# A change to a kernel

A Trainium2 kernel in raw Bass. Each change is traced through the code before it is run; then its result is given, and at the end why.

## The inputs

From the reference program:

~~~python
kernel_name = 'mk_perceiver_d1_seqx_r2_522e7c'
~~~

The reference program's inputs, by name, type and shape:

~~~text
x: float32 [1, 256, 512]
ctx_1024: float32 [1, 25088, 512]
L0_xattn_Wq: float32 [512, 512]
L0_xattn_Wk: float32 [512, 512]
L0_xattn_Wv: float32 [512, 512]
L0_xattn_gq: float32 [32]
L0_xattn_bq: float32 [32]
L0_xattn_gk: float32 [32]
L0_xattn_bk: float32 [32]
L0_xattn_Wp: float32 [512, 512]
L0_xattn_bp: float32 [512]
L0_attn_qkv_w: float32 [512, 1536]
L0_attn_qkv_b: float32 [1536]
L0_attn_out_w: float32 [512, 512]
L0_attn_out_b: float32 [512]
L0_ffn_ln_g: float32 [512]
L0_ffn_ln_b: float32 [512]
L0_ffn_router_w: float32 [512, 8]
L0_ffn_up_W: float32 [8, 512, 2048]
L0_ffn_up_b: float32 [8, 2048]
L0_ffn_down_W: float32 [8, 2048, 512]
L0_ffn_down_b: float32 [8, 512]
L0_ffn_spec0_W: float32 [2, 2048, 2048]
L0_ffn_spec0_b: float32 [2, 2048]
L0_ffn_ln0_g: float32 [2, 2048]
L0_ffn_ln0_b: float32 [2, 2048]
L0_ffn_spec1a_W: float32 [2, 2048, 1024]
L0_ffn_spec1a_b: float32 [2, 1024]
L0_ffn_spec1b_W: float32 [2, 1024, 2048]
L0_ffn_spec1b_b: float32 [2, 2048]
L0_ffn_ln1_g: float32 [2, 2048]
L0_ffn_ln1_b: float32 [2, 2048]
L0_ffn_spec2_W: float32 [2, 2048, 2048]
L0_ffn_spec2_b: float32 [2, 2048]
~~~

## The kernel

This version passes the check below. Parts that the changes do not touch are left out, as marked.

~~~python
from contextlib import ExitStack
import concourse.bass as bass
from concourse import mybir
TOK, C, H, D = 256, 512, 16, 32
NK = 25088
P = 128
TT, CT = TOK // P, C // P
KT = NK // P
HG = P // D
DR = D - 1
CR = H * DR
NG = H // HG
F, E, HALVES = 2048, 8, 2
FT = F // P
UNIT = 3
# ... lines 16 to 47 left out
SPREAD = 1.0 / (D - D ** 0.5)
# ... lines 49 to 76 left out
def perceiver_block(nc, a, out, NKT=KT):
    f32, f32r = mybir.dt.float32, mybir.dt.float32r
    ALU, ACT, AX = mybir.AluOpType, mybir.ActivationFunctionType, mybir.AxisListType.X
    last_unit = (NKT - 1) // UNIT
    life = ExitStack()
    with life:
        def sb(name, shape, dt=f32, scope=life):
            return scope.enter_context(nc.sbuf_tensor(name, shape, dt))
        def ps(name, shape, scope):
            return scope.enter_context(nc.psum_tensor(name, shape, f32))
# ... lines 87 to 89 left out
        def once(name):
            if name not in named:
                named[name] = sem(name)
            return named[name]
        setup = ExitStack()
        wq = sb("wq", [P, CT, C], f32, setup)
# ... lines 96 to 109 stand in the diff
            if i == WR // 2:
                late_slots = ExitStack()
                qkv_w = sb("qkv_w", [P, CT, 3 * C], f32, late_slots)
                wp = sb("wp", [P, CT, C], f32, late_slots)
# ... lines 114 to 118 left out
        kt_hi, kt_lo = [sb("kt_hi2", [P, NG, P], f32r, lent)], [sb("kt_lo2", [P, NG, P], f32r, lent)]
# ... lines 120 to 122 left out
        o_sum = sb("o_sum", [P, NG, TOK])
        x = sb("x_rows", [P, TT, C])
        xn = sb("x_norm", [P, TT, C])
        ident = sb("ident", [P, P])
        neg_half = sb("neg_half", [P, 1])
        stat = sb("stat", [P, 4, 32])
# ... lines 129 to 141 left out
        wk_hi = sb("wk_hi", [P, CT, CR], f32r, attn)
        wk_lo = sb("wk_lo", [P, CT, CR], f32r, attn)
        wv_hi = sb("wv_hi", [P, CT, C], f32r, attn)
        wv_lo = sb("wv_lo", [P, CT, C], f32r, attn)
        q_hi = sb("q_hi", [P, NG, TOK], f32r, attn)
        q_lo = sb("q_lo", [P, NG, TOK], f32r, attn)
        k_c = sb("k_centred", [P, H, DR], f32, attn)
        k_sq = sb("k_sq", [P, H, DR], f32, attn)
        k_var = sb("k_var", [P, 3, H], f32, attn)
# ... lines 151 to 157 left out
        kv_ps = ps("kv_ps", [P, 2, C], psum_a)
        s_ps = ps("s_ps", [P, 6, 2, TOK], psum_a)
# ... lines 160 to 163 left out
        qk_t = sb("qk_t", [P, 2, NG, TOK], f32, mid)
        first_scores = sb("first_scores", [P, HG, NG, P], f32, mid)
        later_scores = sb("later_scores", [P, HG, NG, P], f32, mid)
        mid_t = sb("mid_t", [P, CT, TOK], f32, mid)
        causal = sb("causal", [P, P], f32, mid)
        ones = sb("ones", [P, P], f32, mid)
        norm = sb("norm", [P, TT, H], f32, mid)
# ... lines 171 to 183 left out
        hid = {n: (sb(f"{n}_hi", [P, FT, TOK], f32r, ffn), sb(f"{n}_lo", [P, FT, TOK], f32r, ffn))
               for n in ("h1", "h2")}
        pre = sb("pre", [P, FT, TOK], f32, ffn)
        stage = [sb(f"stage{i}", [P, TOK], f32, ffn) for i in range(4)]
        sq = [sb(f"sq{i}", [P, 4, TOK], f32, ffn) for i in range(2)]
        sq_total = sb("sq_total", [P, 4, TOK], f32, ffn)
        hid["xn"] = (sb("xn_hi", [P, CT, TOK], f32r, ffn), sb("xn_lo", [P, CT, TOK], f32r, ffn))
        gate_t = sb("gate_t", [E, TOK], f32, ffn)
        mean_w = sb("mean_w", [P, P], f32, ffn)
        moment = sb("moment", [P, 4, TOK], f32, ffn)
        pre_sum = sb("pre_sum", [P, TOK], f32, ffn)
# ... lines 195 to 199 left out
        f_ps = ps("f_ps", [P, 4, 512], psum_f)
        m_ps = ps("m_ps", [P, 2, 512], psum_f)
        psum_f.close()
        ffn.close()
# ... lines 204 to 210 stand in the diff
        raw_in = [sem(f"raw_in{i}") for i in range(3)]
        ctx_hi_made, ctx_lo_made = sem("ctx_hi_made"), sem("ctx_lo_made")
        k_made, v_made = sem("k_made"), sem("v_made")
        k_sq_made, k_sum_made = sem("k_sq_made"), sem("k_sum_made")
# ... lines 215 to 242 left out
        def tile_of(it, r, more=0):
            return times(it, 2 * UNIT, r + more)
# ... lines 245 to 255 left out
        def per_row(ap2, n):
            return ap2.unsqueeze(2).to_broadcast([ap2.shape[0], ap2.shape[1], n])
        def repeat(ap2, n):
            return ap2.unsqueeze(1).to_broadcast([ap2.shape[0], n, ap2.shape[1]])
# ... lines 260 to 273 left out
        def vector_high(name, n):
            return n % 2 == 1 if name in NORMS else name.startswith("up") and n % 4 == 3
        def y_count(half, name):
            return 2 + 2 * (half * len(DOWNS) + DOWNS.index(name))
# ... lines 278 to 284 stand in the diff
                t = tile_of(it, r)
                tile = a["ctx"][t] if isinstance(t, int) else \
                    a["ctx"][bass.ds(t, 1)].rearrange("o p n -> (o p) n")
                sp.dma_start(raw[r % 3][:].rearrange("p a b -> p (a b)"), tile).then_inc(raw_in[r % 3], 16)
# ... lines 289 to 291 left out
            for name, dst in (("bias_rows", rows), ("out_w", out_w), ("ln_rows", lnv),
                              ("router_w", router_w), ("down_b", down_b), ("bias_cols", vec)):
                sp.dma_start(dst[:], a[name]).then_inc(once(name + "_in"), 16)
            def put_keys(it, r):
                sp.wait_ge(k_blocked, tile_of(it, r, 1))
                for b in range(HG):
                    sp.dma_start(k_dram[r % 2][:, b].rearrange("(q d) n -> d q n", q=HG),
                                 k_blocks[r % 2][b * D:(b + 1) * D]).then_inc(k_put[r % 2], 16)
            def get_keys(it, r):
                sp.wait_ge(k_put[r % 2], moved(it, r, HG))
# ... lines 302 to 308 left out
            def weight_part(n):
                name, dst, c, cols = ("wp", wp, n, slice(0, C)) if n < CT else \
                    ("qkv_w", qkv_w, n % CT, slice((n // CT - 1) * C, n // CT * C))
                sp.dma_start(dst[:, c, cols], a[name][:, c, cols]).then_inc(once(name + "_in"), 16)
# ... lines 313 to 335 left out
        def _(pool):
            g = nc.gpsimd
            own, count = sem("pool_own"), [0]
            def link(ins):
                count[0] += 1
                ins.then_inc(own, 1)
                pool.wait_ge(own, count[0])
            def deviations(n, tag):
                pool.wait_ge(once(tag + "_var"), 1)
                g.tensor_tensor(stat[:, 2, 0:n], stat[:, 3, 0:n], neg_half[:].to_broadcast([P, n]),
                                ALU.pow).then_inc(once(tag + "_dev"), 1)
            link(g.memset(neg_half[:], -0.5))
            link(g.memset(k_eps[:], 1e-5))
            link(g.memset(ident[:], 0.0))
            link(g.affine_select(out=ident[:], in_=ident[:], compare_op=ALU.not_equal, fill=1.0,
                                 base=0, pattern=[[-1, P]], channel_multiplier=1))
            c3 = basis[:].rearrange("p (b d) -> p b d", b=HG)
            link(g.memset(basis[:], -SPREAD))
            link(g.affine_select(out=c3, in_=c3, compare_op=ALU.is_ge, fill=0.0, base=0,
                                 pattern=[[-D, HG], [0, DR]], channel_multiplier=1))
            link(g.affine_select(out=c3, in_=c3, compare_op=ALU.is_ge, fill=0.0, base=D - 1,
                                 pattern=[[D, HG], [0, DR]], channel_multiplier=-1))
            link(g.affine_select(out=c3, in_=c3, compare_op=ALU.not_equal, fill=float(D) ** -0.5,
                                 base=-DR, pattern=[[-D, HG], [0, DR]], channel_multiplier=1))
            g.affine_select(out=c3, in_=c3, compare_op=ALU.not_equal, fill=1.0 - SPREAD, base=0,
# ... lines 361 to 366 stand in the diff
                g.tensor_tensor(ctx_lo[r % 2][:], raw[r % 3][:], ctx_hi[r % 2][:].bitcast(f32),
                                ALU.subtract).then_inc(ctx_lo_made, 1)
            def deviation(it, r):
                pool.wait_ge(k_sum_made, tile_of(it, r, 1))
                g.tensor_tensor(k_var[:, 1], k_var[:, 0], k_eps[:].to_broadcast([P, H]), ALU.add)\
# ... lines 372 to 374 left out
                g.tensor_tensor(k_var[:, 2], k_var[:, 1], neg_half[:].to_broadcast([P, H]), ALU.pow)\
                    .then_inc(k_dev_made, 1)
            def step(it, r, last=False):
                if not last:
                    low_part(it, r + 1)
# ... lines 380 to 386 stand in the diff
            with pool.Fori(1, NKT // 6) as it:
                for r in range(6):
                    step(it, r)
            for r in range(NKT // 6 * 6, NKT):
                step(0, r, last=(r == NKT - 1))
            pool.wait_ge(once("xn_made"), TT)
            pool.wait_ge(once("bias_rows_in"), 16)
            g.tensor_tensor(x[:], x[:], repeat(rows[:, 0], TT), ALU.add).then_inc(once("x_offset"), 1)
# ... lines 395 to 397 left out
            link(g.affine_select(out=causal[:], in_=causal[:], compare_op=ALU.is_ge, fill=0.0, base=0,
                                 pattern=[[1, P]], channel_multiplier=-1))
            g.memset(ones[:], 1.0).then_inc(once("mid_consts"), 1)
            def half_deviations(tag, first, n):
                for i in range(TT):
                    pool.wait_ge(once(tag + "_var"), i + 1)
                    cols = slice(first + n * i, first + n * (i + 1))
                    g.tensor_tensor(stat[:, 2, cols], stat[:, 3, cols], neg_half[:].to_broadcast([P, n]),
                                    ALU.pow).then_inc(once(tag + "_dev"), 1)
            half_deviations("x1", 0, 1)
            pool.wait_ge(once("x1n_made"), TT)
            g.tensor_tensor(x[:], x[:], repeat(rows[:, 1], TT), ALU.add).then_inc(once("x1_offset"), 1)
# ... lines 410 to 412 left out
            g.affine_select(out=lower[:], in_=lower[:], compare_op=ALU.is_ge, fill=0.0, base=-1,
                            pattern=[[1, E], [-1, E]], channel_multiplier=0)\
# ... lines 415 to 417 left out
        def _(act):
            s = nc.scalar
            def sigmoid(it, u, run):
# ... lines 421 to 425 left out
                s.activation(probs[run][:], s_ps[:], ACT.Sigmoid).then_inc(probs_made, 1)
            def square(it, r):
                act.wait_ge(k_made, tile_of(it, r, 1))
                wait(act, k_sum_made, tile_of(it, r))
                s.activation(k_sq[:].rearrange("p h d -> p (h d)"), kv_ps[:, 0, 0:CR], ACT.Square,
                             scale=float(D) ** -0.5).then_inc(k_sq_made, 1)
                wait(act, k_normed, tile_of(it, r))
                s.activation(k_c[:].rearrange("p h d -> p (h d)"), kv_ps[:, 0, 0:CR], ACT.Copy)\
                    .then_inc(k_kept, 1)
            def unit(it, u):
                sigmoid(it, u, 0)
                sigmoid(it, u, 1)
                square(it, UNIT * u + 1)
                sigmoid(it, u, 2)
# ... lines 440 to 447 stand in the diff
            act.wait_ge(s_made, 2)
            s.activation(probs[1][:, 0:4], s_ps[:, 0:4], ACT.Sigmoid).then_inc(probs_made, 1)
            with act.Fori(0, (last_unit - 1) // 2) as it:
                unit(it, 1)
# ... lines 452 to 455 left out
            def high(half, q, base, i):
                act.wait_ge(w_in[i % RAW], at(half, 8 * CHUNKS_HALF, q, 32, 8 * base + 16 * (i // 2 + 1)))
                act.wait_ge(w_used, at(half, CHUNKS_HALF, q, 4, base + i + 1))
                s.activation(w_hi[i][:], w_raw[i % RAW][:], ACT.Copy).then_inc(w_hi_made, 1)
            high(0, 0, 0, 0)
            high(0, 0, 0, 1)
            for i in range(TT):
                act.wait_ge(once("x1n_turned"), i + 1)
                s.activation(mid_t[:, 2:4, i * P:(i + 1) * P],
                             mid_ps[:, x1_bank[i][1], 0:2 * P].rearrange("p (c t) -> p c t", c=2),
                             ACT.Copy).then_inc(once("x1_t_high"), 1)
# ... lines 467 to 470 left out
            def copy_turned(i, which):
                act.wait_ge(once("qk_turned"), 2 * i + (1 if which == K else 2))
                s.activation(qk_t[:, which, :, i * P:(i + 1) * P],
                             mid_ps[:, turned_bank[i, which]].rearrange("p (g t) -> p g t", g=NG),
                             ACT.Copy).then_inc(once("qk_t_made"), 1)
# ... lines 476 to 485 left out
            s.activation(mid_t[:, :, 0:P], mid_ps[:, first_values_bank].rearrange("p (c t) -> p c t", c=CT),
                         ACT.Copy).then_inc(once("first_values_t"), 1)
            act.wait_ge(once("old_scores"), 1)
            for h in (3, 2, 0, 1):
                s.activation(first_scores[:, h], mid_ps[:, old_bank[h]].rearrange("p (g t) -> p g t", g=NG),
                             ACT.Copy).then_inc(once("old_copied"), 1)
            for j in range(2):
                act.wait_ge(once("later_values"), j + 1)
                s.activation(mid_t[:, 2 * j:2 * j + 2, P:TOK],
                             mid_ps[:, later_values_bank[j], 0:TOK].rearrange("p (c t) -> p c t", c=2),
                             ACT.Copy).then_inc(once("later_values_t"), 1)
            high(0, 0, 0, 3)
            act.sem_inc(f_read, 4)
# ... lines 499 to 526 left out
            for half in range(HALVES):
                for name, kind, kt, src, dst, e in LAYERS:
# ... lines 529 to 534 left out
                    for q in quads(act, name, kt):
                        for i in range(4):
                            for n in spread_tiles(name, q, i):
                                apply(half, APPLY_IN[name], n)
                            for j in range(per):
# ... lines 540 to 548 left out
                                if kind == "gelu":
                                    act.wait_ge(h_made, at(half, TILES_HALF, q, 4 * per,
                                                           STAGE_BASE[name] + n + 1))
                                    ins = s.activation(stage[slot][:], f_ps[:, slot, 0:TOK], ACT.Gelu, bias=bias)
                                    if not vector_high(name, n):
                                        ins = s.activation(one(hid[dst][0], q * (4 * per) + n),
                                                           f_ps[:, slot, 0:TOK], ACT.Gelu, bias=bias)
                                    ins.then_inc(f_read, 1)
                                else:
                                    if name in APPLY_IN:
                                        act.wait_ge(applied, half * (2 * FT) + (q * (4 * per) + n + 1))
                                    s.activation(one(pre, q * (4 * per) + n), f_ps[:, slot, 0:TOK],
# ... lines 561 to 567 left out
        def _(dve):
            v = nc.vector
            own, count = sem("dve_own"), [0]
            def link(ins):
                count[0] += 1
                ins.then_inc(own, 1)
                dve.wait_ge(own, count[0])
                return ins
            def low(half, q, base, i):
                dve.wait_ge(w_hi_made, at(half, CHUNKS_HALF, q, 4, base + i + 1))
                v.tensor_tensor(w_lo[i][:], w_raw[i % RAW][:], w_hi[i][:].bitcast(f32), ALU.subtract)\
                    .then_inc(w_lo_made, 1)
            def row_stats(src, tag):
                for i in range(TT):
                    link(v.bn_stats(row_stat[:, i], src[:, i]))
                    link(v.bn_aggr(row_mean[:, i], row_stat[:, i]))
                v.tensor_scalar(stat[:, 3, 0:TT], row_mean[:, :, 1], 1e-5, None, ALU.add)\
                    .then_inc(once(tag + "_var"), 1)
                dve.wait_ge(once(tag + "_dev"), 1)
            def layernorm_rows(dst, src, tag):
                row_stats(src, tag)
# ... lines 589 to 607 stand in the diff
                dve.wait_ge(raw_in[r % 3], times(it, 32, 16 * (r // 3 + 1)))
                wait(dve, v_made, tile_of(it, r, -1))
                v.tensor_copy(ctx_hi[r % 2][:], raw[r % 3][:]).then_inc(ctx_hi_made, 1)
            def split_keys(it, r):
                dve.wait_ge(k_moved[r % 2], moved(it, r))
                if not isinstance(it, int) or r >= UNIT:
                    u, place = (r - 1) // UNIT, (r - 1) % UNIT
                    dve.wait_ge(s_made, runs_of(it, u, place + 2))
                hi, lo = (k[r % 3][:].rearrange("p g (b k) -> p b g k", b=HG) for k in (kt_hi, kt_lo))
                rows_ = k_rows[r % 2][:].rearrange("p b (g k) -> p b g k", g=NG)
                v.tensor_copy(hi, rows_).then_inc(kt_hi_made, 1)
                dve.wait_ge(kt_hi_made, tile_of(it, r, 1))
                v.tensor_tensor(lo, rows_, hi.bitcast(f32), ALU.subtract).then_inc(kt_lo_made, 1)
            def copy_values(it, r):
                dve.wait_ge(v_made, tile_of(it, r, 1))
                if not isinstance(it, int) or r >= 2 * UNIT:
                    dve.wait_ge(attended_high, unit_of(it, (r - 1) // UNIT, 0))
                v.tensor_copy(v_sb[r % 6][:], kv_ps[:, 1]).then_inc(v_copied, 1)
            def sum_squares(it, r):
                dve.wait_ge(k_sq_made, tile_of(it, r, 1))
                v.tensor_reduce(k_var[:, 0], k_sq[:], AX, ALU.add).then_inc(k_sum_made, 1)
            def normalise(it, r):
                dve.wait_ge(k_kept, tile_of(it, r, 1))
                dve.wait_ge(k_dev_made, tile_of(it, r, 1))
                wait(dve, k_blocked, tile_of(it, r))
                v.tensor_tensor(k_n[:, :, 0:DR], k_c[:], per_row(k_var[:, 2], DR), ALU.mult)\
                    .then_inc(k_normed, 1)
                dve.wait_ge(k_normed, tile_of(it, r, 1))
                wait(dve, kt_lo_made, tile_of(it, r, -1))
                v.transpose(k_blocks[r % 2][:].rearrange("p q (g k) -> p q g k", g=NG),
                            k_n[:].rearrange("p (g q) d -> p q g d", g=NG)).then_inc(k_blocked, 1)
            def sum_outputs(it, u, first=False):
                for half, attended, summed in ((0, attended_low, summed_low), (1, attended_high, summed_high)):
                    part = slice(2 * half, 2 * half + 2)
# ... lines 642 to 644 left out
                    else:
                        dve.wait_ge(summed, unit_of(it, u))
                        v.tensor_tensor(o_sum[:, part], o_sum[:, part], o_ps[:, part], ALU.add).then_inc(summed, 1)
            def step(it, r, split=True):
                high_part(it, r + 1)
                sum_squares(it, r)
                copy_values(it, r)
                normalise(it, r)
                if split:
                    split_keys(it, r - 1)
            def unit(it, u, first=False):
                sum_outputs(it, u - 1, first)
                split_keys(it, UNIT * u)
                step(it, UNIT * u + 1, split=False)
                step(it, UNIT * u + 2)
                step(it, UNIT * u + 3)
# ... lines 661 to 706 stand in the diff
            with dve.Fori(0, (last_unit - 5) // 2) as it:
                unit(it, 3)
                unit(it, 4)
            unit(0, last_unit - 2)
            unit(0, last_unit - 1)
            sum_outputs(0, last_unit - 1)
            split_keys(0, NKT - 1)
            sum_outputs(0, last_unit)
            dve.wait_ge(once("x_offset"), 1)
            for i in range(TT):
                dve.wait_ge(once("cross_made"), i + 1)
                link(v.tensor_tensor(x[:, i], x[:, i], mid_ps[:, cross_bank[i]], ALU.add))
                link(v.bn_stats(row_stat[:, i], x[:, i]))
                link(v.bn_aggr(row_mean[:, i], row_stat[:, i]))
                v.tensor_scalar(stat[:, 3, i:i + 1], row_mean[:, i, 1:2], 1e-5, None, ALU.add)\
                    .then_inc(once("x1_var"), 1)
            for i in range(TT):
                dve.wait_ge(once("x1_dev"), i + 1)
                v.tensor_scalar(xn[:, i], x[:, i], row_mean[:, i, 0:1], stat[:, 2, i:i + 1],
                                ALU.subtract, ALU.mult).then_inc(once("x1n_made"), 1)
# ... lines 727 to 731 left out
            def with_bias(i, which, n):
                dve.wait_ge(once("piece_made"), n)
                return v.tensor_tensor(qkv[:, i, which * C:(which + 1) * C], mid_ps[:, piece_bank[i, which]],
                                       rows[:, 2 + which], ALU.add)
            def feature(i, which):
                n = 3 * i + (1 if which == K else 2)
                part = slice(which * C, (which + 1) * C)
# ... lines 739 to 742 left out
                return v.scalar_tensor_tensor(qk_new[:, i, part], qkv[:, i, part], 0.0, qk_min[:, i, part],
                                              ALU.max, ALU.add)
            def normalise_queries(i):
                by_head = [t[:, i, 0:C].rearrange("p (h d) -> p h d", h=H) for t in (qk_min, qk_new)]
                dve.wait_ge(once("key_sums"), i + 1)
                link(v.tensor_tensor(qk_min[:, i, 0:C], mid_ps[:, key_sum_bank[i]], qk_new[:, i, 0:C], ALU.mult))
# ... lines 749 to 765 left out
            for h in range(HG):
                v.tensor_tensor(first_scores[:, h], mid_ps[:, old_bank[h]].rearrange("p (g t) -> p g t", g=NG),
                                repeat(causal[:], NG), ALU.mult).then_inc(once("first_masked"), 1)
            dve.wait_ge(once("new_scores"), 1)
            for h in range(HG):
                v.tensor_tensor(later_scores[:, h], mid_ps[:, new_bank[h]].rearrange("p (g t) -> p g t", g=NG),
                                repeat(causal[:], NG), ALU.mult).then_inc(once("later_masked"), 1)
            dve.wait_ge(once("x1_offset"), 1)
            dve.wait_ge(once("ln_rows_in"), 16)
            for i in range(TT):
                dve.wait_ge(once("self_made"), i + 1)
                link(v.tensor_tensor(x[:, i], x[:, i], mid_ps[:, self_bank[i]], ALU.add))
                dve.sem_inc(once("x2_made"), 1)
# ... lines 779 to 787 left out
                v.scalar_tensor_tensor(nx[:, i], nx[:, i], stat[:, 2, 4 + 2 * i:5 + 2 * i], lnv[:, 1],
                                       ALU.mult, ALU.add).then_inc(once("nx_made"), 1)
# ... lines 790 to 793 left out
            for i in range(TT):
# ... lines 795 to 797 left out
                v.tensor_tensor(xn_lo[:, :, rows_], turned[i], xn_hi[:, :, rows_].bitcast(f32),
                                ALU.subtract).then_inc(once("xn_split"), 1)
            for i in range(TT):
                v.tensor_copy(nx_t[:, :, i * P:(i + 1) * P], turned[i]).then_inc(once("nx_t_made"), 1)
            for i in range(TT):
                v.tensor_scalar(xn[:, i], x[:, i], row_mean[:, i, 0:1], stat[:, 2, 5 + 2 * i:6 + 2 * i],
                                ALU.subtract, ALU.mult).then_inc(once("xn_rows_made"), 1)
            dve.wait_ge(once("xn_rows_made"), TT)
            v.tensor_tensor(x[:], x[:], xn[:], ALU.add).then_inc(once("x_with_rows"), 1)
            low(0, 0, 0, 3)
            dve.sem_inc(h_made, 4)
# ... lines 809 to 814 left out
            def router_gates():
# ... lines 816 to 820 left out
                shape = [P, TT, E, E]
# ... lines 822 to 834 left out
            def low_tile(half, q, per_q, name, dst, n):
# ... lines 836 to 839 left out
                v.tensor_tensor(lo, stage[n % 4][:], hi.bitcast(f32), ALU.subtract).then_inc(h_made, 1)
            def low_applied(half, norm, n):
# ... lines 842 to 845 left out
                v.tensor_tensor(lo, stage[n % 4][:], hi.bitcast(f32), ALU.subtract).then_inc(h_made, 1)
            def normalisation(half, step, norm):
                k0 = NORMS.index(norm) if norm else 0
                var, root, scratch = moment[:, 1], moment[:, 2], moment[:, 3]
                if step == "mean":
                    dve.wait_ge(mean_made, half * 2 + (k0 + 1))
                    v.tensor_copy(moment[:, 0], m_ps[:, 0, 0:TOK]).then_inc(mean_copied, 1)
# ... lines 853 to 883 left out
                if step == "scale":
                    for k in range(4):
                        part = pre[:, 4 * k:4 * k + 4]
                        v.tensor_tensor(part, part, repeat(root, 4), ALU.mult).then_inc(scaled, 1)
# ... lines 888 to 894 left out
            def add_expert(half, name, e, i):
# ... lines 896 to 901 left out
                v.scalar_tensor_tensor(x[:, i], y_ps[:, i], rt[:, 5, i, (E // 2) * half + e:(E // 2) * half + e + 1],
                                       x[:, i], ALU.mult, ALU.add).then_inc(y_read, 1)
            def router_step(name, q, i):
                if (name, q, i) == ("spec1b", 0, 0):
                    dve.wait_ge(once("gates_turned"), 1)
                    v.tensor_copy(gate_t[:], m_ps[0:E, 0, TOK:2 * TOK]).then_inc(once("gate_t_made"), 1)
                if (name, q, i) == ("spec1b", 1, 0):
                    dve.wait_ge(once("x_with_rows"), 1)
                    for t in range(TT):
                        dve.wait_ge(y_made, t + 1)
                        v.tensor_tensor(x[:, t], x[:, t], y_ps[:, t], ALU.add).then_inc(y_read, 1)
            for half in range(HALVES):
                for name, kind, kt, src, dst, e in LAYERS:
# ... lines 915 to 920 left out
                    for q in quads(dve, name, kt):
                        for i in range(4):
                            for n in spread_tiles(name, q, i):
                                low_applied(half, APPLY_IN[name], n)
                            for j in range(per):
                                if kind == "gelu":
                                    low_tile(half, q, 4 * per, name, dst, i * per + j)
# ... lines 928 to 940 left out
        def _(pe):
            t = nc.tensor
            def turn_rows(dst, src_rows, made, turned):
                for i in range(TT):
                    pe.wait_ge(once(made), i + 1)
                    for c in range(CT):
# ... lines 947 to 966 stand in the diff
                n_out = (CR, C)[which]
                ins = t.matmul(kv_ps[:, which, 0:n_out], left[r % 2][:, c], right[:, c],
                               start=(c == 0 and n == 0), stop=(c == CT - 1 and n == 2))
                if c == CT - 1 and n == 2:
                    ins.then_inc((k_made, v_made)[which], 1)
            def projection(it, r, first=0, last=24, summed=None):
                for m in range(first, last):
                    if m == 0:
                        pe.wait_ge(ctx_lo_made, tile_of(it, r, 1))
                        wait(pe, k_kept, tile_of(it, r))
                        if summed is not None:
                            pe.wait_ge(summed_low, unit_of(it, summed, 1))
                    if m == 12:
                        wait(pe, v_copied, tile_of(it, r))
                        if summed is not None:
                            pe.wait_ge(summed_high, unit_of(it, summed, 1))
                    project(it, r, m // 12, m % 12 // 3, m % 3)
# ... lines 984 to 987 left out
            def scores(it, u, run):
                wait(pe, probs_made, runs_of(it, u, run))
                for k in range(UNIT):
                    number = UNIT * run + k
                    r, grp = UNIT * u - 2 + number // NG, number % NG
                    if k == 0 or grp == 0:
                        pe.wait_ge(kt_lo_made, tile_of(it, r, 1))
                    ins = score_group(r, grp, k, runs_of(it, u, run + 1))
                ins.then_inc(s_made, 1)
            def score_group(r, grp, k, runs):
# ... lines 998 to 1000 left out
                for n, (key, q) in enumerate(((hi, q_hi), (hi, q_lo), (lo, q_hi))):
                    for h in range(HG):
                        own = slice(D * h, D * h + D)
                        bank, side = slot(k, h)
                        ins = t.matmul(s_ps[:, bank, side], key[own, grp], q[own, grp],
# ... lines 1006 to 1009 left out
            def attend(r, grp, number, start=False):
                for h in range(HG):
                    first = P * grp + D * h
                    bank, side = slot(number % UNIT, h)
                    ins = t.matmul(o_ps[D * h:D * h + D, grp], v_sb[r % 6][:, first:first + D],
                                   probs[number // UNIT][:, bank, side], start=start, stop=False,
                                   skip_group_check=True)
                return ins
            def attend_unit(it, u):
                first = UNIT * u - 2
                pe.wait_ge(probs_made, runs_of(it, u, 4))
                pe.wait_ge(v_copied, tile_of(it, first, 2 * UNIT))
                pe.wait_ge(k_kept, tile_of(it, first, 2 * UNIT))
                for grp in range(3):
                    ins = attend(first, grp, grp, start=(grp != 1))
                ins.then_inc(attended_first, 1)
                for j in (1, 2):
                    for grp in (0, 1):
                        ins = attend(first + j, grp, NG * j + grp)
                ins.then_inc(attended_low, 1)
                attend(first, 3, 3)
                for j in (1, 2):
                    for grp in (2, 3):
                        ins = attend(first + j, grp, NG * j + grp)
                ins.then_inc(attended_high, 1)
            def unit(it, u):
                scores(it, u, 0)
                attend_unit(it, u - 1)
                scores(it, u, 1)
                projection(it, UNIT * u + 1, summed=u - 1)
                scores(it, u, 2)
# ... lines 1041 to 1060 stand in the diff
            ins.then_inc(s_made, 1)
            projection(0, 3)
            pe.wait_ge(probs_made, 1)
            pe.sem_inc(s_begun, 2)
# ... lines 1065 to 1067 left out
            pe.wait_ge(v_copied, UNIT + 1)
            pe.wait_ge(k_kept, UNIT + 1)
# ... lines 1070 to 1074 left out
            projection(0, 4, summed=0)
            scores(0, 1, 2)
            projection(0, 5)
            scores(0, 1, 3)
            projection(0, 6)
# ... lines 1080 to 1083 left out
            first = UNIT * last_unit - 2
# ... lines 1085 to 1089 left out
            for run in range(4):
                pe.wait_ge(probs_made, runs_of(0, last_unit, run + 1))
                for k in range(UNIT):
                    number = UNIT * run + k
                    grp = number % NG
                    ins = attend(first + number // NG, grp, number, start=(number in (0, 2)))
                    if number == NG * 2 + 1:
# ... lines 1097 to 1158 left out
            pe.sem_inc(w_used, 2)
# ... lines 1160 to 1164 left out
            pe.wait_ge(once("first_masked"), HG)
# ... lines 1166 to 1180 left out
            pe.wait_ge(once("old_copied"), HG)
            pe.wait_ge(once("later_masked"), HG)
            for j in range(2):
                for grp in (2 * j, 2 * j + 1):
                    dst = mid_ps[:, later_values_bank[j], (grp - 2 * j) * P:(grp - 2 * j + 1) * P]
# ... lines 1186 to 1227 left out
            for half in range(HALVES):
                for name, kind, kt, src, dst, e in LAYERS:
# ... lines 1230 to 1237 left out
                    for q in quads(pe, name, kt):
                        for i in range(4):
# ... lines 1240 to 1255 left out
                            for j in range(per):
# ... lines 1257 to 1261 left out
                                for k in range(kt):
                                    if i == 0 and j == 0:
                                        source(k)
                                    for m, (w, r) in enumerate(((hi, s_hi), (hi, s_lo), (lo, s_hi))):
                                        ins = t.matmul(f_ps[:, slot, 0:TOK], w[:, k, cols], r[:, k],
# ... lines 1267 to 1274 left out
def kernel(**inputs):
    import numpy as np
    import concourse.bacc as bacc
    from concourse.bass_utils import run_bass_kernel_spmd as run
    i = {k: np.asarray(v) for k, v in inputs.items()}
    f = {k[len("L0_ffn_"):]: v for k, v in i.items() if k.startswith("L0_ffn_")}
    xa = {k[len("L0_xattn_"):]: v for k, v in i.items() if k.startswith("L0_xattn_")}
    def chunks(w):
        return w.reshape(-1, P, w.shape[1]).transpose(1, 0, 2)
    def stream(w, name):
        k, n = w.shape
# ... lines 1286 to 1293 left out
    for half in range(HALVES):
        for name, kind, kt, src, dst, e in LAYERS:
# ... lines 1296 to 1301 left out
    arrays = {
        "x": chunks(i["x"][0]),
        "ctx": i["ctx_1024"][0].reshape(KT, P, CT, P).transpose(0, 3, 2, 1).reshape(KT, P, C),
        "wq": chunks(xa["Wq"].T),
# ... lines 1306 to 1312 stand in the diff
        "out_w": chunks(i["L0_attn_out_w"]),
        "ln_rows": np.broadcast_to(np.stack([f["ln_g"], f["ln_b"]]), (P, 2, C)),
        "router_w": chunks(f["router_w"]),
        "down_b": f["down_b"],
        "bias_cols": np.concatenate([columns(f[n]) for n in (
            "up_b", "spec0_b", "ln0_g", "ln0_b", "spec1a_b", "spec1b_b", "ln1_g", "ln1_b", "spec2_b")],
            axis=1),
        "w": np.concatenate(w),
    }
    arrays = {k: np.ascontiguousarray(v) for k, v in arrays.items()}
    nc = bacc.Bacc("TRN2", target_bir_lowering=False, num_devices=1,
                   dynamic_dma_scratch_size=1024)
    given = {k: nc.dram_tensor(k + "_dram", v.shape, mybir.dt.from_np(v.dtype), kind="ExternalInput").ap()
# ... lines 1326 to 1329 left out
    return r.results[0]["out_dram"].transpose(1, 0, 2).reshape(1, TOK, C)
~~~

## The check

Each version is built for the chip and then run in the instruction-level simulator with its race detector on. The run must end, and the outputs must be finite and agree with the reference within bounds. A version can fail by a data race, a semaphore race, a deadlock, NaN or inf, wrong values, a read of memory that it has not written, or a refusal by the build. The simulator fills memory that was never written with NaN and refuses most reads of bytes that still belong to an earlier tile. The race detector takes semaphore waits and drains, with what follows from them, as order. Queue order serves between TensorE's matmuls and transposes, except in the row-tile case below; on another engine it does not order a compute instruction's write after an earlier compute instruction's read, whatever the distance. It also counts as data races, when nothing orders them, two engines on one PSUM bank and 32-partition quadrant, reads included; two matmuls from different row tiles of one tiling mode into one bank and quadrant; and two Pool instructions in which different Q7 cores both read or both write the same 16 partitions, the cores being counted from each operand's start partition. A wait on an engine's compute instruction covers its earlier compute instructions. Most reads of SBUF or PSUM bytes last written under another tensor's name are refused, padding included.

## Change 1, to the kernel above

~~~diff
--- before.py
+++ after.py
@@ -96,14 +96,20 @@
         wk = sb("wk_rows", [P, CT, C], f32, setup)
         wv = sb("wv", [P, CT, C], f32, setup)
         basis = sb("basis", [P, HG * DR], f32, setup)
-        head_vecs = sb("head_vecs", [P, 4, D], f32, setup)
+        head_cols = sb("head_cols", [P, 4], f32, setup)
+        own_head = sb("own_head", [P, HG], f32, setup)
+        key_map = sb("key_map", [P, HG, D], f32, setup)
+        query_map = sb("query_map", [P, HG, D], f32, setup)
+        shift_in = sb("shift_in", [P, 1], f32, setup)
+        shift = sb("shift", [P, 1], f32, setup)
+        q_t = sb("q_t", [P, NG, TOK], f32, setup)
         x_t = sb("x_t", [P, CT, TOK], f32, setup)
         big = [sb(f"setup_big{i}", [P, TT, C], f32, setup) for i in range(2)]
         setup.close()
         first_slots = ExitStack()
-        probs = [sb(f"probs{i}", [P, 6, 2, TOK], f32, first_slots) for i in range(2)]
         k_blocks = [sb(f"k_blocks{i}", [P, HG, C // HG], f32, first_slots) for i in range(2)]
         k_rows = [sb(f"k_rows{i}", [P, HG, C // HG], f32, first_slots) for i in range(2)]
+        probs = [sb(f"probs{i}", [P, 6, 2, TOK], f32, first_slots) for i in range(2)]
         first_slots.close()
         w_hi, w_lo = [], []
         for i in range(WR):
@@ -204,7 +210,9 @@
         def as_rows(t):
             return t.rearrange("p a b -> p (a b)").rearrange("p (t c) -> p t c", t=TT)
         nx_t, nx = pre[:, 0:CT], as_rows(pre[:, 8:12])
-        q_turned_in = s_ps[:, 0:2].rearrange("p a b t -> p (a b) t")
+        q_ps = s_ps[:, 0:2].rearrange("p a b t -> p a (b t)")
+        q_turned_in = s_ps[:, 2:4].rearrange("p a b t -> p (a b) t")
+        q_based = s_ps[:, 4:6].rearrange("p a b t -> p (a b) t")
         x_turned_in = s_ps[:, 4:6].rearrange("p a b t -> p (a b) t")
         o_ps = kv_ps[:].rearrange("p a (g t) -> p (a g) t", g=2)
         k_dram = [nc.dram_tensor(f"k_dram{i}", (P, HG, C // HG), f32).ap() for i in range(2)]
@@ -278,7 +286,7 @@
         block = life.enter_context(nc.Block())
         @block.sync
         def _(sp):
-            for name, dst in (("x", x), ("wq", wq), ("wk", wk), ("wv", wv), ("head_vecs", head_vecs)):
+            for name, dst in (("x", x), ("wq", wq), ("wk", wk), ("wv", wv), ("head_cols", head_cols)):
                 sp.dma_start(dst[:], a[name]).then_inc(once(name + "_in"), 16)
             def load_ctx(it, r):
                 wait(sp, ctx_lo_made, tile_of(it, r, -2))
@@ -361,6 +369,14 @@
                             pattern=[[-D, HG], [-1, DR]], channel_multiplier=1).then_inc(once("consts"), 1)
             link(g.memset(k_n[:, :, D - 1:D], 1.0))
             deviations(TT, "x")
+            link(g.memset(own_head[:], 1.0))
+            link(g.affine_select(out=own_head[:], in_=own_head[:], compare_op=ALU.is_ge, fill=0.0, base=0,
+                                 pattern=[[-D, HG]], channel_multiplier=1))
+            g.affine_select(out=own_head[:], in_=own_head[:], compare_op=ALU.is_ge, fill=0.0, base=D - 1,
+                            pattern=[[D, HG]], channel_multiplier=-1).then_inc(once("own_head_made"), 1)
+            pool.wait_ge(once("wv_high"), 1)
+            g.tensor_tensor(wv_lo[:, 0:2], wv[:, 0:2], wv_hi[:, 0:2].bitcast(f32), ALU.subtract)\
+                .then_inc(once("wv_split"), 1)
             def low_part(it, r):
                 pool.wait_ge(ctx_hi_made, tile_of(it, r, 1))
                 wait(pool, v_made, tile_of(it, r, -1))
@@ -380,7 +396,10 @@
                 deviation(it, r)
             low_part(0, 0)
             low_part(0, 1)
-            deviations(TT * H, "q")
+            for i in range(TT):
+                pool.wait_ge(once("q_var"), i + 1)
+                g.tensor_tensor(stat[:, 2, H * i:H * i + H], stat[:, 3, H * i:H * i + H],
+                                neg_half[:].to_broadcast([P, H]), ALU.pow).then_inc(once("q_dev"), 1)
             deviation(0, 0)
             for r in range(1, 6):
                 step(0, r)
@@ -440,8 +459,21 @@
                 square(it, UNIT * u + 2)
                 sigmoid(it, u, 3)
                 square(it, UNIT * u + 3)
-            for r in range(UNIT):
-                square(0, r)
+            def wk_part(c):
+                return s_ps[:, c].rearrange("p j t -> p (j t)")[:, 0:CR]
+            for c in range(CT):
+                act.wait_ge(once("wk_centred"), c + 1)
+                s.activation(wk_hi[:, c], wk_part(c), ACT.Copy).then_inc(once("wk_high"), 1)
+                if c == 1:
+                    act.wait_ge(once("wv_in"), 16)
+                    s.activation(wv_hi[:], wv[:], ACT.Copy).then_inc(once("wv_high"), 1)
+            square(0, 0)
+            for i in range(TT):
+                act.wait_ge(once("q_turned"), i + 1)
+                s.activation(q_t[:, :, i * P:(i + 1) * P], q_turned_in[:, :, i * P:(i + 1) * P], ACT.Copy)\
+                    .then_inc(once("q_t_made"), 1)
+            square(0, 1)
+            square(0, 2)
             act.wait_ge(s_made, 1)
             s.activation(probs[0][:], s_ps[:], ACT.Sigmoid).then_inc(probs_made, 1)
             square(0, UNIT)
@@ -589,19 +621,22 @@
                 for i in range(TT):
                     v.tensor_scalar(dst[:, i], src[:, i], row_mean[:, i, 0:1], stat[:, 2, i:i + 1],
                                     ALU.subtract, ALU.mult).then_inc(once(tag + "n_made"), 1)
-            def layernorm(dst, src, cen, sqr, eps, tag, meanwhile):
-                n, w = dst.shape[1], dst.shape[2]
-                link(v.tensor_reduce(stat[:, 1, 0:n], src, AX, ALU.add))
-                link(v.tensor_scalar(stat[:, 0, 0:n], stat[:, 1, 0:n], 1.0 / w, None, ALU.mult))
-                link(v.tensor_tensor(cen, src, per_row(stat[:, 0, 0:n], w), ALU.subtract))
-                dve.sem_inc(once(tag + "_read"), 1)
+            def query_moments(i):
+                heads = slice(H * i, H * i + H)
+                src, cen, sqr = (b.rearrange("p (h d) -> p h d", h=H) for b in (q_ps[:, i], big[0][:, i], big[1][:, i]))
+                dve.wait_ge(once("q_made"), i + 1)
+                link(v.tensor_reduce(stat[:, 1, heads], src, AX, ALU.add))
+                link(v.tensor_scalar(stat[:, 0, heads], stat[:, 1, heads], 1.0 / D, None, ALU.mult))
+                link(v.tensor_tensor(cen, src, per_row(stat[:, 0, heads], D), ALU.subtract))
                 link(v.tensor_tensor(sqr, cen, cen, ALU.mult))
-                link(v.tensor_reduce(stat[:, 1, 0:n], sqr, AX, ALU.add))
-                v.tensor_scalar(stat[:, 3, 0:n], stat[:, 1, 0:n], 1.0 / w, eps, ALU.mult, ALU.add)\
-                    .then_inc(once(tag + "_var"), 1)
-                meanwhile()
-                dve.wait_ge(once(tag + "_dev"), 1)
-                link(v.tensor_tensor(dst, cen, per_row(stat[:, 2, 0:n], w), ALU.mult))
+                link(v.tensor_reduce(stat[:, 1, heads], sqr, AX, ALU.add))
+                v.tensor_scalar(stat[:, 3, heads], stat[:, 1, heads], 1.0 / D, 1e-5, ALU.mult, ALU.add)\
+                    .then_inc(once("q_var"), 1)
+            def query_rows(i):
+                cen = big[0][:, i].rearrange("p (h d) -> p h d", h=H)
+                dve.wait_ge(once("q_dev"), i + 1)
+                v.tensor_tensor(cen, cen, per_row(stat[:, 2, H * i:H * i + H], D), ALU.mult)\
+                    .then_inc(once("q_rows_made"), 1)
             def high_part(it, r):
                 if isinstance(it, int) and 2 * UNIT * it + r >= NKT:
                     return
@@ -661,46 +696,48 @@
             dve.wait_ge(once("consts"), 1)
             dve.wait_ge(once("x_in"), 16)
             layernorm_rows(xn, x, "x")
-            dve.wait_ge(once("wv_in"), 16)
-            link(v.tensor_copy(wv_hi[:], wv[:]))
-            v.tensor_tensor(wv_lo[:], wv[:], wv_hi[:].bitcast(f32), ALU.subtract)\
-                .then_inc(once("wv_split"), 1)
             dve.wait_ge(once("xn_turned"), TT)
             v.tensor_copy(x_t[:], x_turned_in).then_inc(once("x_t_made"), 1)
-            dve.wait_ge(once("wk_centred"), 1)
-            for c in range(CT):
-                wk_ps = s_ps[:, c].rearrange("p j t -> p (j t)")[:, 0:CR]
-                link(v.tensor_copy(wk_hi[:, c], wk_ps))
-                link(v.tensor_tensor(wk_lo[:, c], wk_ps, wk_hi[:, c].bitcast(f32), ALU.subtract))
-            dve.sem_inc(once("wk_split"), 1)
+            dve.wait_ge(once("own_head_made"), 1)
+            dve.wait_ge(once("head_cols_in"), 16)
+            gq, bq, gk, bk = (head_cols[:, i:i + 1] for i in range(4))
+            link(v.tensor_scalar(key_map[:, :, 0:DR], basis[:].rearrange("p (b d) -> p b d", b=HG), gk, None, ALU.mult))
+            link(v.tensor_scalar(key_map[:, :, DR], own_head[:], bk, None, ALU.mult))
+            link(v.tensor_scalar(query_map[:], key_map[:], gq, float(D) ** -0.5, ALU.mult, ALU.mult))
+            v.tensor_scalar(shift_in[:], bq, float(D) ** -0.5, None, ALU.mult).then_inc(once("maps_made"), 1)
+            def wk_low(c):
+                dve.wait_ge(once("wk_high"), c + 1)
+                v.tensor_tensor(wk_lo[:, c], s_ps[:, c].rearrange("p j t -> p (j t)")[:, 0:CR],
+                                wk_hi[:, c].bitcast(f32), ALU.subtract).then_inc(once("wk_split"), 1)
+            wk_low(0)
+            wk_low(1)
             high_part(0, 0)
+            wk_low(2)
             high_part(0, 1)
-            dve.wait_ge(once("q_made"), 1)
-            heads = [b[:].rearrange("p t (h d) -> p (t h) d", h=H) for b in big]
-            qn, tmp = heads
-            layernorm(qn, kv_ps[:].rearrange("p t (h d) -> p (t h) d", h=H), qn, tmp, 1e-5, "q",
-                      lambda: sum_squares(0, 0))
-            dve.wait_ge(once("head_vecs_in"), 16)
-            gq, bq, gk, bk = (repeat(head_vecs[:, i], TT * H) for i in range(4))
-            link(v.tensor_tensor(qn, qn, gq, ALU.mult))
-            link(v.tensor_tensor(qn, qn, bq, ALU.add))
-            link(v.tensor_scalar(big[0][:], big[0][:], float(D) ** -0.5, None, ALU.mult))
-            link(v.tensor_tensor(tmp, qn, bk, ALU.mult))
-            link(v.tensor_reduce(stat[:, 0, 0:TT * H], tmp, AX, ALU.add))
-            link(v.tensor_tensor(qn, qn, gk, ALU.mult))
-            link(v.tensor_reduce(stat[:, 1, 0:TT * H], qn[:, :, 0:DR], AX, ALU.add))
-            link(v.tensor_scalar(stat[:, 2, 0:TT * H], qn[:, :, DR], float(D) ** -0.5, None, ALU.mult))
-            link(v.scalar_tensor_tensor(stat[:, 1, 0:TT * H], stat[:, 1, 0:TT * H], -SPREAD,
-                                        stat[:, 2, 0:TT * H], ALU.mult, ALU.add))
-            link(v.tensor_tensor(tmp[:, :, 0:DR], qn[:, :, 0:DR], per_row(stat[:, 1, 0:TT * H], DR), ALU.add))
-            v.tensor_copy(tmp[:, :, D - 1], stat[:, 0, 0:TT * H]).then_inc(once("q_rows_made"), 1)
-            dve.wait_ge(once("q_turned"), 1)
-            link(v.tensor_copy(q_hi[:], q_turned_in))
-            v.tensor_tensor(q_lo[:], q_turned_in, q_hi[:].bitcast(f32), ALU.subtract)\
+            wk_low(3)
+            dve.wait_ge(once("wv_high"), 1)
+            v.tensor_tensor(wv_lo[:, 2:4], wv[:, 2:4], wv_hi[:, 2:4].bitcast(f32), ALU.subtract)\
+                .then_inc(once("wv_split"), 1)
+            dve.wait_ge(once("shift_made"), 1)
+            v.tensor_copy(shift[:], kv_ps[:, 0, 0:1]).then_inc(once("shift_copied"), 1)
+            query_moments(0)
+            query_moments(1)
+            query_rows(0)
+            sum_squares(0, 0)
+            query_rows(1)
+            copy_values(0, 0)
+            high_part(0, 2)
+            normalise(0, 0)
+            sum_squares(0, 1)
+            copy_values(0, 1)
+            dve.wait_ge(once("shift_copied"), 1)
+            dve.wait_ge(once("q_based"), 1)
+            link(v.tensor_scalar(q_hi[:], q_based, shift[:], None, ALU.add))
+            v.scalar_tensor_tensor(q_lo[:], q_based, shift[:], q_hi[:].bitcast(f32), ALU.add, ALU.subtract)\
                 .then_inc(once("q_parts_made"), 1)
-            normalise(0, 0)
-            copy_values(0, 0)
-            for r in range(1, UNIT + 1):
+            normalise(0, 1)
+            split_keys(0, 0)
+            for r in range(2, UNIT + 1):
                 step(0, r)
             unit(0, 1, first=True)
             unit(0, 2)
@@ -947,20 +984,24 @@
                         ins = t.transpose(dst(c, i), src_rows[:, i, c * P:(c + 1) * P], ident[:])
                     ins.then_inc(once(turned), 1)
             pe.wait_ge(once("consts"), 1)
+            turn_rows(lambda c, i: x_turned_in[:, c, i * P:(i + 1) * P], xn, "xn_made", "xn_turned")
             pe.wait_ge(once("wk_in"), 16)
             for c in range(CT):
                 for b in range(CT):
                     dst = s_ps[:, c].rearrange("p j t -> p (j t)")[:, b * HG * DR:(b + 1) * HG * DR]
                     ins = t.matmul(dst, wk[:, b, c * P:(c + 1) * P], basis[:], start=True, stop=True)
-            ins.then_inc(once("wk_centred"), 1)
-            turn_rows(lambda c, i: x_turned_in[:, c, i * P:(i + 1) * P], xn, "xn_made", "xn_turned")
+                ins.then_inc(once("wk_centred"), 1)
+            pe.wait_ge(once("maps_made"), 1)
+            t.matmul(kv_ps[:, 0, 0:1], key_map[:].rearrange("p h d -> p (h d)"), shift_in[:], start=True, stop=True)\
+                .then_inc(once("shift_made"), 1)
             pe.wait_ge(once("x_t_made"), 1)
             pe.wait_ge(once("wq_in"), 16)
+            pe.wait_ge(once("wk_split"), 2)
             for i in range(TT):
                 for c in range(CT):
-                    ins = t.matmul(kv_ps[:, i], x_t[:, c, i * P:(i + 1) * P], wq[:, c],
+                    ins = t.matmul(q_ps[:, i], x_t[:, c, i * P:(i + 1) * P], wq[:, c],
                                    start=(c == 0), stop=(c == CT - 1))
-            ins.then_inc(once("q_made"), 1)
+                ins.then_inc(once("q_made"), 1)
             def project(it, r, which, c, n):
                 hi, lo = ((wk_hi, wk_lo), (wv_hi, wv_lo))[which]
                 left, right = ((ctx_hi, hi), (ctx_lo, hi), (ctx_hi, lo))[n]
@@ -1041,20 +1082,27 @@
                 projection(it, UNIT * u + 2)
                 scores(it, u, 3)
                 projection(it, UNIT * u + 3)
-            pe.wait_ge(once("wk_split"), 1)
-            pe.wait_ge(once("wv_split"), 1)
-            pe.wait_ge(once("q_read"), 1)
-            projection(0, 0)
-            pe.wait_ge(once("q_rows_made"), 1)
+            pe.wait_ge(once("wk_split"), CT)
+            pe.wait_ge(once("shift_copied"), 1)
+            projection(0, 0, 0, 12)
+            pe.wait_ge(once("wv_split"), 2)
+            projection(0, 0, 12, 24)
+            projection(0, 1, 0, 12)
+            for i in range(TT):
+                pe.wait_ge(once("q_rows_made"), i + 1)
+                for grp in range(NG):
+                    ins = t.transpose(q_turned_in[:, grp, i * P:(i + 1) * P],
+                                      big[0][:, i, grp * P:(grp + 1) * P], ident[:])
+                ins.then_inc(once("q_turned"), 1)
+            projection(0, 1, 12, 24)
+            pe.wait_ge(once("q_t_made"), TT)
             for grp in range(NG):
-                for i in range(TT):
-                    ins = t.transpose(q_turned_in[:, grp, i * P:(i + 1) * P],
-                                      big[1][:, i, grp * P:(grp + 1) * P], ident[:])
-            ins.then_inc(once("q_turned"), 1)
+                ins = t.matmul(q_based[:, grp], query_map[:].rearrange("p h d -> p (h d)"), q_t[:, grp],
+                               start=True, stop=True)
+            ins.then_inc(once("q_based"), 1)
+            projection(0, 2)
             pe.wait_ge(once("q_parts_made"), 1)
             pe.sem_inc(w_used, 2)
-            projection(0, 1)
-            projection(0, 2)
             pe.wait_ge(kt_lo_made, 1)
             for grp in range(3):
                 ins = score_group(0, grp, grp, 1)
@@ -1306,7 +1354,7 @@
         "wk": chunks(xa["Wk"]),
         "wv": chunks(xa["Wv"].T),
         "wp": chunks(xa["Wp"].T),
-        "head_vecs": np.broadcast_to(np.stack([xa["gq"], xa["bq"], xa["gk"], xa["bk"]]), (P, 4, D)),
+        "head_cols": np.tile(np.stack([xa["gq"], xa["bq"], xa["gk"], xa["bk"]], axis=1), (HG, 1)),
         "bias_rows": np.broadcast_to(
             np.concatenate([xa["bp"], i["L0_attn_out_b"], i["L0_attn_qkv_b"]]).reshape(5, C), (P, 5, C)),
         "qkv_w": chunks(i["L0_attn_qkv_w"]),
~~~

### Trace

**Step 1. Hunks in order.**
- Setup SBUF: `head_vecs` goes; `head_cols`, `own_head`, `key_map`, `query_map`, `shift_in`, `shift` and `q_t` come. In `first_slots`, `probs` moves behind `k_blocks` and `k_rows`.
- PSUM views: `q_ps` is s_ps banks 0-1, `q_turned_in` moves to 2-3, `q_based` is 4-5, and `x_turned_in` stays at 4-5.
- SP loads `head_cols` in place of `head_vecs`.
- Pool builds `own_head`, makes half of `wv_lo`, and takes q's power in two parts (`q_var`, `q_dev`).
- ACT makes `wk_hi`, `wv_hi` and `q_t`, interleaved with `square`.
- DVE gets `query_moments`, `query_rows`, the maps, `wk_low` and a new prologue order.
- PE reorders its setup, adds the shift matmul and the `q_based` matmul, and splits the projections.
- Host: `head_cols` is a tile of shape [128, 4].

**Step 2. SBUF overlay.** Per partition, `wq` is at 0-8192, `wk` to 16384, `wv` to 24576, then the small tensors, `q_t`, `x_t` and `big`, ending near 42.5 KB. In `first_slots`, `k_blocks` and `k_rows` take 0-8192 and `probs` takes 8192-32768. Can `normalise(0, 0)` write `k_blocks[0]` while `wq` is still read? DVE has passed `dve.wait_ge(once("q_made"), i + 1)` with i = 1, so the last matmul on `wq` is complete. `probs[0]` covers `wk` and part of `wv`; its first write waits on `s_made`, behind PE's waits on `wv_split` 2 and `q_parts_made`. `probs[1]` covers `query_map`, `shift` and `q_t`, with the same cover. The timing of `weight_part` loads over `big` lies in left-out lines.

**Step 3. Values.** Is the new algebra the old one? `key_map` columns 0-30 are `basis` times gk, and column 31 is `own_head` times bk. `query_map` adds gq and D^-0.5. `shift` is key_map^T times bq·D^-0.5. The old rows were basis^T(gk(gq·q+bq)D^-0.5) with the bk sum in column 31, so linearity gives equality. `own_head` keeps p-32b >= 0 and 31+32b-p >= 0, which is the block indicator. The host tile repeats the 32 values four times, matching p % 32. Equal.

**Step 4. Legality and first writers.** `q_lo` reads one PSUM tensor, `q_based`, and one SBUF tensor, `q_hi`; the Trainium skill's PSUM page allows at most one PSUM tensor input on VectorE, and a pointer scalar does not count. Pool touches only SBUF in `wv_lo[:, 0:2]`. `head_cols` has `head_cols_in`, `own_head` has `own_head_made`, `basis` has `consts`, and `key_map` is written by two linked instructions before `query_map` reads it. Each first read has a writer under that name.

**Step 5. wk banks 0-3.** PE fills bank c and increments `wk_centred`; ACT reads bank c after c+1; DVE's `wk_low(c)` waits for `wk_high` c+1. So ACT and DVE never share a bank here. PE writes `q_ps` into banks 0 and 1 after `wk_split` >= 2, so both readers have left those banks. DVE reads bank 0 in `query_moments(0)` while PE may write bank 1: different banks. The `shift` copy reads kv bank 0 before `shift_copied`, which PE awaits before `projection(0, 0, 0, 12)`.

**Step 6. Semaphores.** `wv_split` gets one increment from Pool and one from DVE; PE waits for the full 2, so neither can stand in for the other. `wk_split` runs 1 to 4 on DVE alone, with waits 2 and `CT`. `q_var` and `q_dev` rise one each per i.

**Step 7. Deadlock.** Pool waits on `wv_high`, which ACT gives after `wk_centred` 2; PE needs the x deviation, which Pool made earlier. DVE's `sum_squares(0, 0)` needs `square(0, 0)`, hence `k_made` 1, hence `ctx_lo_made` 1 and `shift_copied`, both already given. ACT's `square(0, 1)` needs `q_turned` 2, hence `q_rows_made` 2, which DVE gives before `copy_values(0, 0)`. Its `k_c` copy needs `k_normed` 1, from `normalise(0, 0)`, with `k_dev_made` 1 coming after Pool's two `q_dev`. PE's `projection(0, 2)` needs `ctx_lo_made` 3 and `k_kept` 2. The chain moves.

**Step 8. Turned queries, banks 2-3.** PE runs, per i, `t.transpose(q_turned_in[:, grp, i * P:(i + 1) * P], ...)` over grp 0-3, then increments `q_turned`. One index of `s_ps` is 2 x 256 fp32 = 2048 B, one bank, so groups 0 and 1 lie in bank 2, groups 2 and 3 in bank 3. For i = 0 columns 0-127 of each group are written; for i = 1 columns 128-255. Both passes therefore touch both banks, on all four quadrants.

ACT runs `act.wait_ge(once("q_turned"), i + 1)` and reads `q_turned_in[:, :, i * P:(i + 1) * P]`. With i = 0 it starts at `q_turned` = 1 and reads banks 2 and 3.

What holds PE's i = 1 transposes back from that read? Only `pe.wait_ge(once("q_rows_made"), 2)`. That increment is `query_rows(1)` on DVE, which follows `q_dev` 2 and, in DVE order, `sum_squares(0, 0)`. The latter waits on `k_sq_made` 1, from ACT's `square(0, 0)`, which stands before the `q_t` loop. Nothing on that path depends on `q_t_made` 1. In the other direction, ACT's first read asks for `q_turned` 1, not 2.

So PE's write (i = 1) and ACT's read (i = 0) of banks 2 and 3 are unordered. The columns are disjoint, but the PSUM page says a different address in the same bank and quadrant still collides. The wait for `q_t_made` TT comes only after both transposes and `projection(0, 1, 12, 24)`.

**Step 9. Remaining banks.** `q_based` writes banks 4-5 after `q_t_made`; `x_turned_in` was read there before `x_t_made`, which PE awaited. The first scores come after `q_parts_made`, so banks 4-5 are free of DVE by then, and banks 2-3 of ACT. `q_hi` and `q_lo` read 4-5 while PE runs `projection(0, 2)` on kv banks. These hold.

**Step 10. Forecast.** Values, waits, legality and space hold on the printed lines. The one fault is in step 8: ACT's copy of the first query half and PE's transposes of the second share PSUM banks 2 and 3 with no wait between. It is unordered on every schedule, so the race detector should report a PSUM bank conflict.

Verdict before the run: it fails with a data race (chance of passing: 4 in 100).

### Result

The version failed with a data race.

~~~text
PsumBankConflict: PSUM bank conflict (core 0): Activation READ(s_ps) and the earlier PE WRITE(s_ps) both use PSUM bank 4, partitions 0-31, and nothing orders them: the earlier instruction is PE instruction #75 and engine Activation is only synchronized with PE instructions through #73.
Prior Instruction I-4731 :  PE Matmult out=[dt.float32@s_ps_set+1408:[[3072, 128], [1, 128]]] in=[dt.float32@ident_set:[[128, 128], [1, 128]], dt.float32@setup_big0_set+640:[[1024, 128], [1, 128]]] start_tensor_calc=True stop_tensor_calc=True is_transpose=True tile_size=(128, 128) tile_position=(0, 0) 
Current Instruction I-649 : ACT Activation wait:S[q_turned]>=1 out=[dt.float32@q_t_set:[[1024, 128], [256, 4], [1, 128]]] in=[dt.float32@s_ps_set+1024:[[3072, 128], [256, 4], [1, 128]], 0, 1, 0] func=ActivationFunctionType.Copy  update:S[q_t_made]++1
~~~

## Trying a fix

Step 8 found this fault: PE #75 writes the second query half at `s_ps_set+1408`, while Activation, synchronized only through #73, reads the first at +1024. Both use bank 4, the third of `s_ps`. PE needs a wait on `q_t_made`, which keeps ACT's per-half start.

~~~diff
--- before.py
+++ after.py
@@ -1091,4 +1091,6 @@
             for i in range(TT):
                 pe.wait_ge(once("q_rows_made"), i + 1)
+                if i > 0:
+                    pe.wait_ge(once("q_t_made"), i)
                 for grp in range(NG):
                     ins = t.transpose(q_turned_in[:, grp, i * P:(i + 1) * P],
~~~

PE's second group of transposes now starts after ACT's first copy has left both banks, and ACT's second copy still waits for `q_turned` 2. The new risk is a cycle: ACT's first copy needs only `square(0, 0)` and `q_turned` 1, both supplied before the new wait. Space and counts stay the same. The remaining doubt is a fault behind the first one, in the reordered prologue or in left-out lines such as the DMA loads. Chance of passing: 85 in 100.

The patched version passed the check.

The run confirms that `pe.wait_ge(once("q_t_made"), i)` orders the second pass behind ACT's first copy, and that no other fault lay behind it in the simulator; it was not run on a chip. The patch cures the fault and keeps the rest of the change. It gives up the overlap of that copy with PE's second transposes. A wait for `q_turned` at `TT` before ACT's loop would serve too, but gives up ACT's start per half.

## Why change 1 failed

The Trainium skill's PSUM page counts two engines in one bank and quadrant as a collision, whatever the columns, and the check does the same. Before the change `q_turned` was incremented once, after the last transpose of all groups and both halves, so the reader started behind every transpose. That page says overlapping accesses raise `PSUM_COLLISION` and mostly give the reader wrong data, so on a chip the copy into `q_t` could be wrong whenever the two overlap.

The trace in hindsight. The forecast was right. Step 8 decided it and holds: it found that "Both passes therefore touch both banks", and that no wait on `q_t_made` 1 stands before PE's second pass. Recounted: `probs` spans 8192 to 32768 and setup ends near 42.5 KB, as step 2 says. Step 2 left the `weight_part` timing open because it rests on left-out lines. The patched version keeps the overlay and the prologue order, so its pass settles that doubt for the simulator only.

To carry over. When a loop hands its output from PE to ACT or DVE pass by pass in PSUM, work out which banks and 32-partition quadrants each pass writes. If a later pass writes a bank and quadrant being read, disjoint columns give no protection. The later pass must be ordered behind the read, or the read behind the later pass, or the passes must use different banks or quadrants.
